# A change to a kernel

A Trainium2 kernel in raw Bass for eight cores. Each change is traced through the code before it is run; then its result is given, and at the end why.

## The inputs

The reference program's inputs, by name, type and shape, before any split over the cores:

~~~text
x: float32 [8, 256, 128]
ctx_1024: float32 [8, 256, 128]
g_xattn: float32 [4]
g_ffn: float32 [4]
L0_xattn_igate_kernel: float32 [384, 4]
L0_xattn_igate_bias: float32 [4]
L0_xattn_fgate_kernel: float32 [384, 4]
L0_xattn_fgate_bias: float32 [4]
L0_xattn_rms_scale: float32 [32]
L0_ffn_router_w: float32 [128, 8]
L0_ffn_w1: float32 [8, 128, 512]
L0_ffn_b1: float32 [8, 512]
L0_ffn_w2: float32 [8, 512, 128]
L0_ffn_b2: float32 [8, 128]
L0_ffn_gamma: float32 [8, 128]
L0_ffn_beta: float32 [8, 128]
L1_xattn_Wq: float32 [128, 128]
L1_xattn_Wk: float32 [128, 128]
L1_xattn_Wv: float32 [128, 128]
L1_ffn_router_w: float32 [32, 128]
L1_ffn_router_bias: float32 [32]
L1_ffn_gate_w: float32 [32, 128, 128]
L1_ffn_up_w: float32 [32, 128, 128]
L1_ffn_down_w: float32 [32, 128, 128]
L1_ffn_sgate_w: float32 [512, 128]
L1_ffn_sup_w: float32 [512, 128]
L1_ffn_sdown_w: float32 [128, 512]
L2_xattn_Wq: float32 [128, 128]
L2_xattn_Wkv: float32 [16, 128]
L2_xattn_Wc: float32 [128, 128]
L2_ffn_q_w: float32 [128, 128]
L2_ffn_q_b: float32 [128]
L2_ffn_k_w: float32 [128, 64]
L2_ffn_k_b: float32 [64]
L2_ffn_v_w: float32 [128, 64]
L2_ffn_v_b: float32 [64]
L2_ffn_o_w: float32 [128, 128]
L2_ffn_o_b: float32 [128]
L2_ffn_router_w: float32 [128, 8]
L2_ffn_router_b: float32 [8]
L2_ffn_w1: float32 [8, 128, 256]
L2_ffn_b1: float32 [8, 256]
L2_ffn_w2: float32 [8, 256, 128]
L2_ffn_b2: float32 [8, 128]
L3_xattn_Wq: float32 [128, 128]
L3_xattn_bq: float32 [128]
L3_xattn_Wk: float32 [128, 128]
L3_xattn_bk: float32 [128]
L3_xattn_Wv: float32 [128, 128]
L3_xattn_bv: float32 [128]
L3_ffn_gate_w: float32 [8, 128]
L3_ffn_lb_bias: float32 [8]
L3_ffn_w1: float32 [8, 128, 128]
L3_ffn_w2: float32 [8, 128, 128]
L3_ffn_cfc: float32 [128, 128]
L3_ffn_cproj: float32 [128, 128]
~~~

## The kernel

This version passes the check below. Parts that the changes do not touch are left out, as marked.

~~~python
from contextlib import ExitStack
import numpy as np
import concourse.bass as bass
from concourse import mybir
F32 = mybir.dt.float32
F16 = mybir.dt.float16
BF16 = mybir.dt.bfloat16
U32 = mybir.dt.uint32
ALU = mybir.AluOpType
ACT = mybir.ActivationFunctionType
X_AXIS = mybir.AxisListType.X
CORES = 8
P = 128
N, D = 256, 128
T = N // P
NHEAD = 16
BLK = 32
HG = P // BLK
GROUPS = NHEAD // HG
NEG = -1e30
BIG = 3e38
# ... lines 22 to 31 stand in the diff
    def __init__(self, sem):
        self.sem, self.n = sem, 0
    def inc(self, ins):
        ins.then_inc(self.sem, 1)
        self.n += 1
    def link(self, eng, ins):
        ins.then_inc(self.sem, 1)
        self.n += 1
        eng.wait_ge(self.sem, self.n)
class Ctx:
    pass
def ln_vector(nc, k, dve, i, prep=(), packs=()):
    st = k.dve_steps
    for t in range(T):
        st.link(dve, nc.vector.bn_stats(k.stats[:, t, :], k.x[:, t, :]))
        nc.vector.bn_aggr(k.mv[:, t, :], k.stats[:, t, :]).then_inc(k.ln_var, 1)
    for p in packs:
        p.vector(dve)
    for t in range(T):
        dve.wait_ge(k.ln_std, T * i + t + 1)
        st.link(dve, nc.vector.reciprocal(k.std[:, t:t + 1], k.std[:, t:t + 1]))
        nc.vector.tensor_scalar(k.xn[:, t, :], k.x[:, t, :], k.mv[:, t, 0:1], k.std[:, t:t + 1],
                                ALU.subtract, ALU.mult).then_inc(k.ln_xn, 1)
    for p in prep:
        p.vector(dve)
def ln_std(nc, k, act, i):
# ... lines 58 to 62 left out
def warm_up(nc, k, products, bank=5):
    for _ in range(products):
        nc.tensor.matmul(k.ps[:, bank, :], k.shift_zeros[:, 0:P], k.shift_zeros[:, :], start=True, stop=True)
def ln_tensor(nc, k, pe, i, prep=(), after=None):
# ... lines 67 to 70 left out
    if WARM[i]:
        warm_up(nc, k, WARM[i])
# ... lines 73 to 75 left out
    if WARM_TURNED[i]:
        warm_up(nc, k, WARM_TURNED[i])
# ... lines 78 to 85 left out
class Loads:
    def __init__(self, nc, k):
        self.k = k
        self.s = {n: k.sem("in_" + n) for n in ("x", "early", "ctx", "first", "first_rows", "consts", "l0f_aux", "l0f_dn", "l1x", "l1f_dn", "l2x",
# ... lines 90 to 132 left out
    def sync(self, nc, sp, attentions):
# ... lines 134 to 136 left out
        sp.dma_start(k.ctx[:, :, :], d["ctx"].rearrange("(t p) d -> p t d", p=P)).then_inc(self.s["ctx"], 16)
# ... lines 138 to 162 left out
def mlstm(nc, k, prep):
# ... lines 164 to 182 left out
    s_ctp, s_ctx, s_wkv, s_mask, s_g, s_a, s_abs, s_soft, s_top, s_em, s_ntop, s_tp, s_cols, s_v, s_st, s_lg, s_d, s_c, s_o, s_n, s_sq, s_ss, s_rs = [
        k.sem("l0x_" + n) for n in ("ctx_tp", "ctxT", "kv_gates", "mask", "gates", "a", "abs_f", "softplus", "m", "exp_m", "neg_top",
# ... lines 185 to 190 left out
    def tensor(pe):
        pe.wait_ge(k.s_fill, 1)
        warm_up(nc, k, WARM_UP)
        pe.wait_ge(L.s["early"], 16)
        pe.wait_ge(L.s["ctx"], 16)
        for t in range(T):
            ins = nc.tensor.transpose(k.ps[:, 5, t * P:(t + 1) * P], k.ctx[:, t, :], k.ident)
# ... lines 198 to 204 left out
        nc.tensor.matmul(gates, wg[:, 0, :], k.xnT[:, :], start=False, stop=True).then_inc(s_g, 1)
        def scores(r):
            hs = slice(HD * r, HD * (r + 1))
            st = k.ps[:, r, :]
            nc.tensor.matmul(st[:, 0:N], k.ctxT[hs, 0:P], k.xnT[hs, :], start=True, stop=True)
            nc.tensor.matmul(st[:, N:W3], k.ctxT[hs, P:N], k.xnT[hs, P:N], start=True, stop=True).then_inc(s_st, 1)
        def mask(r):
            nc.tensor.matmul(lg_bank(r)[:, 0:W3], k.identb[:, :], k.cmask[:, :], start=True, stop=False, skip_group_check=True)
        def log_decay(r):
            lg = lg_bank(r)
            sel = k.head_row[:, r * P:(r + 1) * P]
            nc.tensor.matmul(lg[:, 0:N], sel, rows, start=False, stop=False, skip_group_check=True)
            nc.tensor.matmul(lg[:, N:W3], sel, rows[:, P:N], start=False, stop=True, skip_group_check=True).then_inc(s_lg, 1)
        def weigh(r):
            pe.wait_ge(s_c, r + 1)
            c = cT[r % 2]
            nc.tensor.matmul(out[:, 0, r, :], c[:, 0:P], Vm[:, 0, r, :], start=True, stop=True)
            nc.tensor.matmul(out[:, 1, r, :], c[:, P:N], Vm[:, 0, r, :], start=True, stop=False)
            nc.tensor.matmul(out[:, 1, r, :], c[:, N:W3], Vm[:, 1, r, :], start=False, stop=True).then_inc(s_o, 1)
        def turn(i, src):
            for t in range(T):
                at = NH * (2 * i + t)
                ins = nc.tensor.transpose(cols_psum[:, at:at + NH], src[:, t * P:(t + 1) * P], k.ident[0:NH, 0:NH])
            ins.then_inc(s_tp, 1)
        for r in range(NH):
# ... lines 230 to 240 stand in the diff
        for r in range(1, NH):
            log_decay(r)
# ... lines 243 to 248 stand in the diff
            if r:
                warm_up(nc, k, 1, 4 + r)
        for p in prep:
            p.tensor(pe)
    def scalar(act):
        st = k.act_steps
        nc.scalar.preload_act_table_set("sqrt_and_others")
        act.wait_ge(k.s_eps, 1)
        ln_std(nc, k, act, 0)
        act.wait_ge(s_ctp, 1)
        nc.scalar.activation(k.ctxT[:, :], k.ps[:, 5, 0:N], ACT.Copy).then_inc(s_ctx, 1)
        ln_scalar(nc, k, act, 0)
        nc.scalar.preload_act_table_set("natural_log_exp_and_others")
        act.wait_ge(s_abs, 1)
        st.link(act, nc.scalar.activation(e1, e1, ACT.Exp))
        nc.scalar.activation(soft, e1, ACT.Ln, bias=1.0).then_inc(s_soft, 1)
        nc.scalar.preload_act_table_set("exp_and_others")
        nc.scalar.activation(k.tanh_g[:, :], k.g_all, ACT.Tanh).then_inc(k.s_tanh, 1)
        L.make_hi(nc, act, 0, scale=False)
        act.wait_ge(s_top, 1)
        nc.scalar.activation(em, m_, ACT.Exp, scale=-1.0).then_inc(s_em, 1)
        L.make_hi(nc, act, 1, scale=False)
        act.wait_ge(s_cols, 1)
        for r in range(NH):
            act.wait_ge(s_lg, r + 1)
# ... lines 274 to 277 left out
            nc.scalar.activation(dT[r % 2][:, N:W3], lg[:, N:W3], ACT.Exp, bias=aT[:, 1, r:r + 1]).then_inc(s_d, 1)
# ... lines 279 to 289 left out
    def pool(pool):
        pool.wait_ge(L.s["ctx"], 16)
        nc.gpsimd.tensor_copy(Vm[:, :, :, 0:HD], k.ctx[:, :, :].rearrange("p t (h e) -> p t h e", h=NH)).then_inc(s_v, 1)
    def vector(dve):
# ... lines 294 to 303 left out
        nc.vector.tensor_copy(k.cmask[:, :], k.mask).then_inc(s_mask, 1)
# ... lines 305 to 324 left out
        for r in range(NH):
            dve.wait_ge(s_st, r + 1)
            dve.wait_ge(s_d, r + 1)
# ... lines 328 to 351 left out
class Feed:
    def __init__(self, nc, k, tag, ln, E, K, kind, router, bias=None, guard=None):
# ... lines 354 to 360 left out
        self.raw, self.ex, self.mask, self.pm = [cut(192 + 64 * i, E) for i in range(4)]
# ... lines 362 to 398 left out
    def pick_vector(self, dve):
# ... lines 400 to 422 left out
        st.link(dve, nc.vector.tensor_tensor(self.mask, logits, self.left[:, :, 0:E], ALU.not_equal))
    def weigh_vector(self, dve, midway=None, scale=1.0):
# ... lines 425 to 428 left out
        if self.kind == "softmax_top":
            st.link(dve, nc.vector.scalar_tensor_tensor(pm, ex, 1.0, self.mask, ALU.add, ALU.mult))
# ... lines 431 to 437 left out
        if self.kind == "softmax_all":
            nc.vector.tensor_tensor(pm, ex, self.mask, ALU.mult)
# ... lines 440 to 442 left out
        else:
            st.link(dve, nc.vector.tensor_tensor(pm, ex, self.mask, ALU.mult))
# ... lines 445 to 792 left out
def values_copy(nc, k, a, bank):
    for t in range(T):
        ins = nc.scalar.activation(a.V[:, t, :, 0:a.dv], values_psum(k, a, bank, t), ACT.Copy)
    return ins
class ContextKeys:
# ... lines 798 to 815 left out
    def scalar(self, act):
# ... lines 817 to 829 left out
        else:
            ins = values_copy(nc, k, a, self.bank)
# ... lines 832 to 846 left out
class ContextChoice:
# ... lines 848 to 859 left out
    def keys(self):
        return self.kv[:, :, 0:8].unsqueeze(2).to_broadcast([P, T, HG, 8])
    def scalar(self, act):
# ... lines 863 to 865 left out
        for part in (0, 2):
            nc.scalar.activation(self.spread(part), self.keys(), ACT.Copy)
        nc.scalar.activation(k.Vc[:, :, 0, :], self.kv[:, :, 8:16], ACT.Copy).then_inc(self.s_hi, 1)
        nc.scalar.activation(k.choice[:, :], k.ps[:, self.banks[0], 0:N], ACT.Copy).then_inc(self.s_hi, 1)
    def vector(self, dve):
        nc, k = self.nc, self.k
        dve.wait_ge(self.s_hi, 1)
        nc.vector.tensor_tensor(self.spread(1), self.keys(), self.spread(0), ALU.subtract)
# ... lines 874 to 878 left out
class Attention:
    PLACED = 16 * NHEAD
    UNITS = 2 * GROUPS
    def __init__(self, nc, k, n, tag, ln, kd, dv, scale, w, K, V, in_sem, keys, bias=None, bias_v=None, done=None):
        self.done, self.after = done, None
        self.nc, self.k, self.n, self.tag, self.ln, self.kd, self.dv, self.scale = nc, k, n, tag, ln, kd, dv, scale
        self.w, self.K, self.V, self.in_sem, self.keys, self.bias, self.bias_v = w, K, V, in_sem, keys, bias, bias_v
        self.own, self.mqa = keys == "own", keys == "chosen"
        self.sign_q, self.sign_k = [k.signs[:, c:c + 1] for c in ((0, 1) if kd == 8 else (2, 3))]
        self.summed = () if self.own else (2, 3)
        self.s_sum = k.sem(f"{tag}_hi_summed_{n}")
        (self.s_pj, self.s_hi, self.s_prep, self.s_mx, self.s_rd, self.s_nm, self.s_mt, self.s_qa, self.s_st, self.s_ex,
         self.s_pv, self.s_ot, self.s_otp) = k.attention_sems
        self.b_pj = self.b_hi = self.b_prep = self.b_nm = self.b_mt = self.b_qa = self.b_pv = self.b_ot = GROUPS * n
        self.b_mx = self.b_rd = NHEAD * n
        self.b_st = self.b_ex = self.UNITS * n
        if bias is not None:
            self.s_sb, self.signed = k.sem(f"{tag}_signed_bias"), k.signed[:, 8 * (n % 2):8 * (n % 2) + 8]
        if keys == "ctx":
            self.key_sems = [k.sem(f"{tag}_keys_{n}") for n in ("projected", "hi", "packed", "placed")]
            self.s_place = self.key_sems[3]
        if self.own:
            self.s_v, self.s_vc = [k.sem(f"{tag}_values{x}") for x in ("", "_copied")]
        if self.mqa:
            self.select_sems()
        self.OT = [k.ps[:, 6 + g % 2, 0:N] for g in range(GROUPS)]
        self.OS = [k.PL_f32[:, g * N:(g + 1) * N] for g in range(GROUPS)]
        self.O = k.ps[:, 2:4, :].rearrange("p t (h e) -> p t h e", h=NHEAD)
        self.MT = [k.ps[:, b, N:N + P].bitcast(F16) for b in (6, 6, 7, 6)]
        self.mx = k.small[:, 0:16].rearrange("p (r t j) -> p r t j", r=2, t=T)
        self.rs = k.small[:, 16:16 + T * NHEAD].rearrange("p (t h) -> p t h", t=T)
        self.attn = k.attn[:, :, 0:NHEAD * dv].rearrange("p t (h e) -> p t h e", h=NHEAD)
    def head(self, j):
        return slice(BLK * j, BLK * (j + 1))
    def place_keys(self, nc, sp):
        k = self.k
        sp.wait_ge(k.s_fill, 3)
        for g in range(GROUPS):
            sp.wait_ge(self.key_sems[2], g // 2 + 1)
            for j in range(HG):
                sp.dma_start(k.KZ[self.head(j), g, j, :], self.K[self.head(j), g, :]).then_inc(self.s_place, 16)
    def rows(self, j):
        return self.head(j) if self.own else slice(0, P)
    def head_keys(self, g, j):
        return self.K[self.head(j), g, :] if self.own else self.k.KZ[:, 0 if self.mqa else g, j, :]
    def q_psum(self, g):
        return self.k.ps[:, (7, 5, 4, 7)[g], 0:N]
    def k_psum(self, g):
        return self.k.ps[:, (7, 5, 4, 7)[g], N:2 * N]
    def proj(self, pe, g):
# ... lines 929 to 936 stand in the diff
            ins = nc.tensor.matmul(self.k_psum(g), self.w["k"][:, g * P:(g + 1) * P], k.xnT[:, :], start=True, stop=True)
        ins.then_inc(self.s_pj, 1)
    def add_hi(self, pe, g):
        nc, k = self.nc, self.k
        pe.wait_ge(self.s_hi, self.b_hi + g + 1)
        ins = nc.tensor.matmul(self.q_psum(g), k.identh[:, :], k.hi[:, g, :], start=False, stop=True, skip_group_check=True)
# ... lines 943 to 951 stand in the diff
    def max_scores(self, pe, g, js):
        nc, k = self.nc, self.k
        pe.wait_ge(self.s_prep, self.b_prep + g + 1)
        if self.keys == "ctx" and g == 0 and js[0] == 0:
            pe.wait_ge(self.s_place, self.PLACED)
        for j in js:
            if 4 * g + j >= 2:
                pe.wait_ge(self.s_rd, self.b_rd + 4 * g + j - 1)
            for t in range(T):
                ins = nc.tensor.matmul(k.ps[:, j % 2, t * N:(t + 1) * N], k.Qs[self.rows(j), g, t * P:(t + 1) * P],
                                       self.head_keys(g, j), start=True, stop=True)
            ins.then_inc(self.s_mx, 1)
    def turn(self, pe, g):
        nc, k = self.nc, self.k
# ... lines 966 to 971 stand in the diff
            ins = nc.tensor.transpose(self.MT[g][:, t * P:(t + 1) * P], k.NM[:, g % 2, t, :], k.identh[:, :])
        ins.then_inc(self.s_mt, 1)
    def scores_T(self, pe, u):
        nc, k, g, hc = self.nc, self.k, u // 2, u % 2
        if hc == 0:
            pe.wait_ge(self.s_qa, self.b_qa + g + 1)
        if g:
            pe.wait_ge(self.s_ex, self.b_ex + u - 1)
        elif hc == 1:
            pe.wait_ge(self.s_prep, self.b_prep + 3)
        for t in range(T):
            for j in (2 * hc, 2 * hc + 1):
                ins = nc.tensor.matmul(k.ps[:, 2 + j, t * N:(t + 1) * N], self.head_keys(g, j)[:, t * P:(t + 1) * P],
                                       k.Qaug[self.rows(j), g % 2, :], start=True, stop=True)
        ins.then_inc(self.s_st, 1)
    def weigh(self, pe, g, parts=range(T)):
        nc, k = self.nc, self.k
        pe.wait_ge(self.s_ex, self.b_ex + 2 * g + 2)
        if g >= 2 and 0 in parts:
            pe.wait_ge(self.s_ot, self.b_ot + g - 1)
        at = 2 * (g % 2)
        probs = k.P32[:, at:at + 2, :].rearrange("p u (j s q) -> p (u j) s q", j=2, s=T)
        for s in parts:
            for j in range(HG):
                ins = nc.tensor.matmul(self.OT[g][self.head(j), :], self.V[:, s, 0 if self.mqa else HG * g + j, :], probs[:, j, s, :],
                                       start=(s == 0), stop=(s == T - 1))
        if T - 1 in parts:
            ins.then_inc(self.s_pv, 1)
    def turn_out(self, pe, g):
        nc, k = self.nc, self.k
        pe.wait_ge(self.s_ot, self.b_ot + g + 1)
        for t in range(T):
            ins = nc.tensor.transpose(k.ps[:, 2 + t, g * P:(g + 1) * P], self.OS[g][:, t * P:(t + 1) * P], k.ident)
        if g == GROUPS - 1:
            ins.then_inc(self.s_otp, 1)
    def tensor(self, pe):
        nc, k = self.nc, self.k
        pe.wait_ge(self.k.loads.s[self.in_sem], 16)
        pe.wait_ge(self.k.s_identh, 1)
        pe.wait_ge(self.k.ln_T, T * (self.ln + 1))
        if self.own:
            pe.wait_ge(self.k.s_fill, 4)
        if self.mqa:
            self.score_context(pe)
        for g in range(2 if self.keys == "ctx" else 3):
            self.proj(pe, g)
        if self.mqa:
            self.choose(pe)
# ... lines 1020 to 1029 stand in the diff
        if not self.own:
            self.add_hi(pe, 3)
        for g in range(GROUPS):
# ... lines 1033 to 1041 stand in the diff
                self.max_scores(pe, g + 2, (0,))
            self.scores_T(pe, 2 * g + 1)
            if g + 2 < GROUPS:
                self.max_scores(pe, g + 2, (1,))
            if 0 < g < GROUPS - 1:
                self.weigh(pe, g - 1, (1,))
        self.weigh(pe, GROUPS - 2)
        pe.wait_ge(self.s_ex, self.b_ex + self.UNITS - 1)
        for g in range(GROUPS - 2):
            self.turn_out(pe, g)
        self.weigh(pe, GROUPS - 1)
        for g in (GROUPS - 2, GROUPS - 1):
            self.turn_out(pe, g)
    def proj_hi(self, act, g):
        nc, k = self.nc, self.k
        act.wait_ge(self.s_pj, self.b_pj + g + 1)
        if self.bias is not None and g == 0:
            act.wait_ge(self.s_sb, 1)
        if self.bias is None and g in self.summed:
            ins = nc.scalar.activation(k.hi[:, g, :], self.q_psum(g), ACT.Identity, scale=self.sign_q)
        elif self.bias is None:
            ins = nc.scalar.activation(k.hi[:, g, :], self.q_psum(g), ACT.Copy)
        else:
            ins = nc.scalar.activation(k.hi[:, g, :], self.q_psum(g), ACT.Identity, bias=self.signed[:, g:g + 1], scale=self.sign_q)
        if self.own:
            if g >= 2:
                act.wait_ge(self.s_prep, self.b_prep + g - 1)
            ins = nc.scalar.activation(k.hi[:, 4 + g % 2, :], self.k_psum(g), ACT.Identity, bias=self.signed[:, 4 + g:5 + g], scale=self.sign_k)
        ins.then_inc(self.s_hi, 1)
    def pack_summed(self, act, g):
        nc, k = self.nc, self.k
        act.wait_ge(self.s_sum, self.summed.index(g) + 1)
        act.wait_ge(self.s_prep, self.b_prep + g)
        if self.bias is None:
            ins = nc.scalar.activation(k.Qs[:, g, :], self.q_psum(g), ACT.Copy)
        else:
            ins = nc.scalar.activation(k.Qs[:, g, :], self.q_psum(g), ACT.Identity, bias=self.bias[:, g:g + 1])
        ins.then_inc(self.s_prep, 1)
    def scalar(self, act):
        nc, k = self.nc, self.k
        for g in range(2 if self.keys == "ctx" else 3):
            self.proj_hi(act, g)
# ... lines 1084 to 1095 stand in the diff
            act.wait_ge(self.s_st, self.b_st + u + 1)
            if u >= 4:
                act.wait_ge(self.s_pv, self.b_pv + u // 2 - 1)
# ... lines 1099 to 1106 stand in the diff
        self.copy_out(act, 3)
        nc.scalar.preload_act_table_set("sqrt_and_others")
    def copy_out(self, act, g):
        act.wait_ge(self.s_pv, self.b_pv + g + 1)
        self.nc.scalar.activation(self.OS[g], self.OT[g], ACT.Copy).then_inc(self.s_ot, 1)
    def pack(self, dve, g):
        nc, k = self.nc, self.k
        dve.wait_ge(self.s_hi, self.b_hi + g + 1)
        if self.bias is None:
            ins = nc.vector.scalar_tensor_tensor(k.Qs[:, g, :], k.hi[:, g, :], self.sign_q, self.q_psum(g), ALU.mult, ALU.add)
        else:
            ins = nc.vector.scalar_tensor_tensor(k.Qs[:, g, :], self.q_psum(g), self.bias[:, g:g + 1], k.hi[:, g, :], ALU.add, ALU.add)
        if self.own:
            ins = nc.vector.scalar_tensor_tensor(self.K[:, g, :], self.k_psum(g), self.bias[:, 4 + g:5 + g],
                                                 k.hi[:, 4 + g % 2, :], ALU.add, ALU.add)
        if self.mqa and g == 0:
            for j in range(2, HG):
                ins = nc.vector.tensor_copy(k.KZ[self.head(j), 0, j, :], self.chosen_keys[self.head(j), :])
        ins.then_inc(self.s_prep, 1)
    def maxima(self, dve, g, js):
        nc, k = self.nc, self.k
        for j in js:
            dve.wait_ge(self.s_mx, self.b_mx + 4 * g + j + 1)
            if g >= 2 and j == 0:
                dve.wait_ge(self.s_nm, self.b_nm + g - 1)
            nc.vector.tensor_reduce(self.mx[:, g % 2, :, j], k.ps[:, j % 2, :].rearrange("p (t n) -> p t n", t=T), X_AXIS,
                                    ALU.max).then_inc(self.s_rd, 1)
    def shift_parts(self, g):
        nm = self.k.NM[:, g % 2, :, :].rearrange("p t (j r) -> p t j r", r=BLK)
        return nm[:, :, :, 0], nm[:, :, :, 1], self.mx[:, g % 2, :, :]
    def shifts_pool(self, pool, g):
# ... lines 1138 to 1145 left out
        nc.gpsimd.tensor_tensor(lo, whole, hi, ALU.subtract).then_inc(self.s_nm, 1)
    def shifts(self, dve, g):
# ... lines 1148 to 1150 left out
        dve.wait_ge(self.s_nm, self.b_nm + g)
        dve.wait_ge(self.s_mt, self.b_mt + g - 1)
        st.link(dve, nc.vector.tensor_scalar(hi, mx, -1.0 / SHIFT, None, ALU.mult))
        nc.vector.scalar_tensor_tensor(lo, mx, -1.0 / SHIFT, hi, ALU.mult, ALU.subtract).then_inc(self.s_nm, 1)
# ... lines 1155 to 1160 left out
    def vector(self, dve):
# ... lines 1162 to 1165 left out
        if self.own:
            self.maxima(dve, 0, (0, 1))
        self.pack(dve, 1)
        self.maxima(dve, 0, range(2 if self.own else 0, HG))
        for g in range(GROUPS - 1):
            ahead = 1 if self.own and g == 0 else 2
            if self.own and g == 0:
                self.pack(dve, 2)
            self.maxima(dve, g + 1, range(ahead))
            self.shift_q(dve, g)
            if self.own and g == 1:
                self.pack(dve, 3)
            self.maxima(dve, g + 1, range(ahead, HG))
        self.shifts(dve, GROUPS - 1)
        self.shift_q(dve, GROUPS - 1)
        dve.wait_ge(self.s_otp, self.n + 1)
        st.link(dve, nc.vector.reciprocal(self.rs, self.O[:, :, :, dv]))
        ins = nc.vector.tensor_tensor(self.attn, self.O[:, :, :, 0:dv], self.rs.unsqueeze(3).to_broadcast([P, T, NHEAD, dv]), ALU.mult)
        if self.done is not None:
            ins.then_inc(self.done, 1)
        else:
            st.link(dve, ins)
    def select_sems(self):
        k, tag = self.k, self.tag
        self.s_score, self.s_oh, self.s_ohtp, self.s_ohT, self.s_sel, self.s_chosen = [
            k.sem(f"{tag}_{x}") for x in ("context_scores", "onehot", "onehot_tp", "onehot_T", "selected", "chosen")]
        as_f16 = lambda u: k.P32[:, u, 0:N].bitcast(F16)
        self.oh = as_f16(0).rearrange("p (t m) -> p t m", t=T)
        self.ohT = as_f16(1).rearrange("p (m q) -> p m q", m=T)
        self.chosen_keys = k.ps[:, 1, 0:N]
        self.ohTp = k.ps[:, 6, 0:N].bitcast(F16)
    def score_context(self, pe):
        nc, k = self.nc, self.k
        for t in range(T):
# ... lines 1200 to 1210 stand in the diff
        ins.then_inc(self.s_sel, 1)
        for t in range(T):
            for m in range(T):
                for i in range(2):
# ... lines 1215 to 1220 stand in the diff
        act.wait_ge(self.s_ohtp, 1)
        nc.scalar.activation(k.P32[:, 1, 0:N].bitcast(F16), self.ohTp, ACT.Copy).then_inc(self.s_ohT, 1)
        act.wait_ge(self.s_sel, 1)
        for j in range(2):
            nc.scalar.activation(k.KZ[self.head(j), 0, j, :], self.chosen_keys[self.head(j), :], ACT.Copy)
        act.wait_ge(self.s_sel, 2)
        nc.scalar.activation(self.V[:, :, 0, 0:8], k.ps[:, 0, 0:T * 8].rearrange("p (t e) -> p t e", t=T),
                             ACT.Copy).then_inc(self.s_chosen, 1)
    def choice_vector(self, dve):
        nc, k, st = self.nc, self.k, self.k.dve_steps
        top = k.small[:, 64:80].rearrange("p (t j) -> p t j", t=T)
        idx = k.small[:, 80:96].rearrange("p (t j) -> p t j", t=T)
        idx_i = k.idx_i[:, :].rearrange("p (t j) -> p t j", t=T)
        for t in range(T):
            dve.wait_ge(self.s_score, t + 1)
            ins = nc.vector.max(top[:, t, :], k.ps[:, 2 + t, 0:N])
        st.link(dve, ins)
        for t in range(T):
            ins = nc.vector.max_index(idx_i[:, t, :], top[:, t, :], k.ps[:, 2 + t, 0:N])
        st.link(dve, ins)
        st.link(dve, nc.vector.tensor_copy(idx, idx_i))
        for t in range(T):
            ins = nc.vector.tensor_scalar(self.oh[:, t, :], k.iota, idx[:, t, 0:1], None, ALU.is_equal)
        ins.then_inc(self.s_oh, 1)
        dve.wait_ge(self.s_sel, 1)
def attention_stage(nc, k, a, add, prep=(), pieces=(), after=None):
    def tensor(pe):
        ln_tensor(nc, k, pe, a.ln, prep, after)
        a.tensor(pe)
    def scalar(act):
        ln_scalar(nc, k, act, a.ln, prep)
        a.scalar(act)
    def pool(pool):
        for g in range(GROUPS):
# ... lines 1255 to 1260 stand in the diff
        ln_vector(nc, k, dve, a.ln, prep)
        a.vector(dve)
        k.dve_steps.link(dve, nc.vector.scalar_tensor_tensor(k.x[:, :, :], k.attn[:, :, :], k.tanh_g[:, add:add + 1], k.x[:, :, :],
                                                             ALU.mult, ALU.add))
    return dict(tensor=tensor, scalar=scalar, gpsimd=pool, vector=vector)
def projected_attention_stage(nc, k, a, add, w_out, later, prep=()):
    s_at = a.done
    s_tp, s_T, s_o = [k.sem(f"{a.tag}_{n}") for n in ("attn_tp", "attn_T", "projected")]
    def tensor(pe):
        ln_tensor(nc, k, pe, a.ln, prep)
        a.tensor(pe)
        warm_up(nc, k, WARM_OUT[0])
        pe.wait_ge(s_at, 1)
        for t in range(T):
            ins = nc.tensor.transpose(k.ps[:, 0, t * P:(t + 1) * P], k.attn[:, t, :], k.ident)
        ins.then_inc(s_tp, 1)
        warm_up(nc, k, WARM_OUT[1])
        pe.wait_ge(s_T, 1)
        for t in range(T):
            ins = nc.tensor.matmul(k.ps[:, 1, t * P:(t + 1) * P], k.attnT[:, t * P:(t + 1) * P], w_out, start=True, stop=True)
        ins.then_inc(s_o, 1)
    def scalar(act):
        ln_scalar(nc, k, act, a.ln, prep)
        a.scalar(act)
        act.wait_ge(s_tp, 1)
        nc.scalar.activation(k.attnT[:, :], k.ps[:, 0, 0:N], ACT.Copy).then_inc(s_T, 1)
    def pool(pool):
        nc.gpsimd.memset(later.V[:, :, :, later.dv:later.dv + 1], 1.0)
        nc.gpsimd.memset(later.V[:, :, :, later.dv + 1:BLK], 0.0).then_inc(k.s_fill, 1)
        for g in range(GROUPS - 1):
            a.shifts_pool(pool, g)
    def vector(dve):
        ln_vector(nc, k, dve, a.ln, prep)
        a.vector(dve)
        dve.wait_ge(s_o, 1)
        k.dve_steps.link(dve, nc.vector.scalar_tensor_tensor(k.x[:, :, :], k.ps[:, 1, 0:N].rearrange("p (t d) -> p t d", t=T),
                                                             k.tanh_g[:, add:add + 1], k.x[:, :, :], ALU.mult, ALU.add))
    return dict(tensor=tensor, scalar=scalar, gpsimd=pool, vector=vector)
class Latent:
    def __init__(self, nc, k, a, w_out, b_out):
        self.nc, self.k, self.a, self.w_out, self.b_out = nc, k, a, w_out, b_out
        self.s_at = a.done
        self.s_tp, self.s_T, self.s_o, self.s_out = [k.sem(f"{a.tag}_{n}") for n in ("attn_tp", "attn_T", "projected", "tokens_T")]
        self.rows = NHEAD * a.dv
def latent_stage(nc, k, lat, g, prep=()):
    a, rows = lat.a, lat.rows
    def tensor(pe):
        ln_tensor(nc, k, pe, a.ln, prep)
        a.tensor(pe)
        warm_up(nc, k, WARM_OUT[0])
        pe.wait_ge(lat.s_at, 1)
        for t in range(T):
            ins = nc.tensor.transpose(k.ps[0:rows, 0, t * P:(t + 1) * P], k.attn[:, t, 0:rows], k.ident)
        ins.then_inc(lat.s_tp, 1)
# ... lines 1315 to 1320 stand in the diff
        a.scalar(act)
        act.wait_ge(lat.s_tp, 1)
        nc.scalar.activation(k.attnT[0:rows, :], k.ps[0:rows, 0, 0:N], ACT.Copy).then_inc(lat.s_T, 1)
        act.wait_ge(lat.s_o, 1)
        nc.scalar.activation(k.xh[:, :], k.ps[:, 1, 0:N], ACT.Identity, bias=lat.b_out).then_inc(g.f.s_xh, T)
        nc.scalar.activation(k.xnT[:, :], k.ps[:, 1, 0:N], ACT.Identity, bias=lat.b_out).then_inc(lat.s_out, 1)
        g.scalar(act)
    def pool(pool):
        for group in range(GROUPS - 1):
            a.shifts_pool(pool, group)
        g.pool(pool)
    def vector(dve):
        ln_vector(nc, k, dve, a.ln, prep)
        a.vector(dve)
        g.f.pads_vector(dve)
        dve.wait_ge(lat.s_out, 1)
        nc.vector.tensor_tensor(k.xl[:, :], k.xnT[:, :], k.xh[:, :], ALU.subtract).then_inc(g.f.s_xl, T)
        g.vector(dve)
    return dict(tensor=tensor, scalar=scalar, gpsimd=pool, vector=vector)
EARLY = dict(ident=P, gates=8, gate_w=3 * 36, gate_b=2)
FIRST = dict(rms=D, mask=N + P)
FIRST_ROWS = dict(head_row=4 * P)
CONSTS = dict(signs=4, shift=1, iota=N)
L1X = dict(q=512, k=512, v=D, router=32, router_b=32)
L2X = dict(q=512, kv=16, full=D, out=D)
L2M = dict(q=512, k=512, v=64, bias=8, bias_v=64, out=D, out_b=1, router=8, router_b=8, b1=16, b2=D)
# ... lines 1347 to 1354 left out
def program(nc, d, out):
    with ExitStack() as ctx:
        k = Ctx()
        k.d = d
        def sb(name, shape, dt=F32):
            return ctx.enter_context(nc.sbuf_tensor(name, shape, dt))
        k.sem = lambda name: ctx.enter_context(nc.semaphore(name))
        k.x, k.xn, k.ctx, k.attn = [sb(n, [P, T, D]) for n in ("x", "xn", "ctx", "attn")]
        k.xnT, k.ctxT, k.attnT = [sb(n, [P, N]) for n in ("xnT", "ctxT", "attnT")]
        k.xh, k.xl = sb("x_hi", [P, N], F16), sb("x_lo", [P, N], F16)
        k.stats, k.mv, k.std = sb("stats", [P, T, 6]), sb("mv", [P, T, 2]), sb("std", [P, T])
        k.early = sb("early", [P, sum(EARLY.values())])
        k.consts, k.ones = sb("consts", [P, sum(CONSTS.values())]), sb("ones", [1, P])
        k.Qs, k.hi = sb("Qs", [P, GROUPS, N], F16), sb("hi", [P, GROUPS + 2, N], F16)
        k.first = k.hi[:, :, :].rearrange("p g n -> p (g n)").bitcast(F32)[:, 0:sum(FIRST.values())]
        k.first_rows = k.Qs[:, :, :].rearrange("p g n -> p (g n)").bitcast(F32)[:, 0:sum(FIRST_ROWS.values())]
        e = {**views(k.early, EARLY), **views(k.consts, CONSTS), **views(k.first, FIRST), **views(k.first_rows, FIRST_ROWS)}
        k.ident, k.g_all, k.gate_w, k.gate_b, k.rms_w, k.mask, k.head_row = [e[n] for n in (
            "ident", "gates", "gate_w", "gate_b", "rms", "mask", "head_row")]
        k.signs, k.shift_rows, k.iota = e["signs"], e["shift"], e["iota"]
        k.identh = sb("identh", [P, P], F16)
        packs = dict(l1x=L1X, l2x=L2X, l2m=L2M, l3x=L3X)
        k.w = {n: sb("w_" + n, [P, sum(spec.values())]) for n, spec in packs.items()}
        w = {n: views(k.w[n], spec) for n, spec in packs.items()}
        k.aux = {"l0f": sb("l0f_aux", [P, L0F_AUX])}
        cols = {t: (d[t + "_up"].shape[1], d[t + "_dn"].shape[1]) for t in ("l0f", "l1f", "l2f", "l3f")}
        k.w_hi, k.w_lo = [sb(n, [P, cols["l0f"][0] + cols["l1f"][0]], F16) for n in ("w_hi", "w_lo")]
        downs = sb("w_down", [P, cols["l0f"][1] + cols["l1f"][1]])
        k.up_at, k.dn, at = {}, {}, [0, 0]
        for t in ("l0f", "l1f"):
            k.up_at[t], k.dn[t] = at[0], downs[:, at[1]:at[1] + cols[t][1]]
            at = [at[0] + cols[t][0], at[1] + cols[t][1]]
        at = [0, 0]
        for t in ("l2f", "l3f"):
            k.up_at[t], k.dn[t] = at[0], downs[:, at[1]:at[1] + cols[t][1]]
            at = [at[0] + cols[t][0], at[1] + cols[t][1]]
        k.ring = sb("ring", [P, RING, PIECE])
        k.KZ, context_keys = sb("KZ", [P, GROUPS, HG, N], F16), sb("K", [P, GROUPS, N], F16)
        k.Qaug, k.NM = sb("Qaug", [P, 2, N], F16), sb("NM", [P, 2, T, P], F16)
        k.choice, k.Kc, k.Vc = sb("choice", [P, N]), sb("Kc", [P, T, P], F16), sb("Vc", [P, T, 2, 8], F16)
# ... lines 1395 to 1401 stand in the diff
        k.G, k.GTf = sb("G", [P, T, 32]), sb("GTf", [8, N])
        k.misc, k.small, k.idx_i = sb("misc", [P, 480]), sb("small", [P, 128]), sb("idx_i", [P, T * 8], U32)
        k.cmask = k.Qaug[:, :, :].rearrange("p r n -> p (r n)").bitcast(BF16)[:, 0:N + P]
        k.identb, k.tanh_g, k.mhalf = sb("identb", [P, P], BF16), sb("tanh_g", [P, 8]), sb("minus_half", [P, 8])
        k.norm_eps = k.mhalf[:, 7:8]
        k.shift_down, k.shift_whole = [sb(n, [P, T, HG]) for n in ("shift_down", "shift_whole")]
        k.ln_eps, k.tanh_mix = sb("ln_eps", [P, 1]), sb("tanh_mix", [P, 1])
        k.ps = ctx.enter_context(nc.psum_tensor("ps", [P, 8, 512], F32))
        k.ln_var, k.ln_std, k.ln_xn, k.ln_tp, k.ln_T = [k.sem("ln_" + n) for n in ("var", "std", "xn", "tp", "T")]
        k.s_fill, k.s_tanh, k.s_eps, k.s_identh = [k.sem(n) for n in ("fill", "tanh", "eps", "identh")]
        k.l0f_downs, k.s_done, k.s_stored = k.sem("l0f_down"), k.sem("x_done"), k.sem("stored")
        k.dve_steps, k.act_steps, k.pool_steps = [Steps(k.sem(n)) for n in ("dve_steps", "act_steps", "pool_steps")]
        k.feed_sems = [k.sem("feed_" + n) for n in ("x_hi", "x_lo", "logits", "exp_arg", "exp", "gates")]
        k.attention_sems = [k.sem("att_" + n) for n in ("proj", "proj_hi", "packed", "max_scores", "maxima", "shifts", "turned",
                                                        "q_shifted", "scores_T", "probs", "weighed", "out_copied", "out_turned")]
        k.loads = Loads(nc, k)
        pairs = lambda a, b: [(e, e + 1) for e in range(a, b, 2)]
        l1, l2, l3 = [k.loads.first[t] for t in ("l1f", "l2f", "l3f")]
        att = [Attention(nc, k, 0, "l1x", 2, 8, 8, float(1 / np.sqrt(8.0)), w["l1x"], context_keys, V8, "l1x", "ctx"),
               Attention(nc, k, 1, "l2x", 4, 8, 8, float(1 / np.sqrt(8.0)), w["l2x"], None, V1, "l2x", "chosen", done=k.sem("l2x_attn")),
               Attention(nc, k, 2, "l2m", 5, 4, 4, 0.5, w["l2m"], own_keys, V4, "l2m", "own", bias=w["l2m"]["bias"],
                         bias_v=w["l2m"]["bias_v"], done=k.sem("l2m_attn")),
               Attention(nc, k, 3, "l3x", 6, 8, 8, float(1 / np.sqrt(128.0)), w["l3x"], context_keys, V8, "l3x", "ctx", bias=w["l3x"]["bias"],
                         bias_v=w["l3x"]["bias_v"])]
        att[3].after = att[0]
# ... lines 1427 to 1440 left out
                  projected_attention_stage(nc, k, att[1], 4, w["l2x"]["out"], att[2], late[1:2]),
                  latent_stage(nc, k, latent, gated[1], late[2:3]), attention_stage(nc, k, att[3], 6), gated_stage(nc, k, 7, gated[2])]
        with nc.Block() as block:
            @block.sync
            def _(sp):
                k.loads.sync(nc, sp, att)
                for t in range(T):
                    sp.wait_ge(k.s_done, t + 1)
                    sp.dma_start(out[t * P:(t + 1) * P, :], k.x[:, t, :]).then_inc(k.s_stored, 16)
                sp.wait_ge(k.s_stored, 16 * T)
            @block.tensor
            def _(pe):
                for stage in stages:
                    stage["tensor"](pe)
            @block.scalar
            def _(act):
                for stage in stages:
                    stage["scalar"](act)
            @block.vector
            def _(dve):
                for stage in stages:
                    stage["vector"](dve)
            @block.gpsimd
            def _(pool):
                nc.gpsimd.memset(k.first_rows, 0.0)
# ... lines 1466 to 1471 stand in the diff
                nc.gpsimd.memset(k.shift_down[:, :, :], -1.0 / SHIFT)
                nc.gpsimd.memset(k.Kc[:, :, :].rearrange("p t n -> p (t n)").bitcast(F32), 0.0)
                for V, dv in ((V8, 8), (V1, 8)):
                    nc.gpsimd.memset(V[:, :, :, dv:dv + 1], 1.0)
                    nc.gpsimd.memset(V[:, :, :, dv + 1:BLK], 0.0)
                Vm = k.P32[:, 2, 0:T * 4 * 33].rearrange("p (t h e) -> p t h e", t=T, h=4)
                nc.gpsimd.memset(Vm[:, :, :, 32:33], 1.0).then_inc(k.s_fill, 1)
                pool.wait_ge(k.s_fill, 2)
                nc.gpsimd.memset(k.Kc[:, :, :].rearrange("p t (j r) -> p (t j) r", r=BLK)[:, :, 0:2], SHIFT)
                nc.gpsimd.memset(k.KZ[:, :, :, :].rearrange("p g j n -> p (g j n)").bitcast(F32), 0.0).then_inc(k.s_fill, 1)
                for stage in stages:
                    stage["gpsimd"](pool)
def joined(spec, parts):
    a = np.zeros((P, sum(spec.values())), np.float32)
    at = 0
    for name, width in spec.items():
        part = parts[name]
        a[0:part.shape[0], at:at + width] = part
        at += width
    return a
def layouts(i):
    o = {}
    f = lambda a: np.ascontiguousarray(a, dtype=np.float32)
    spread = lambda a: np.repeat(f(a).reshape(1, -1), P, 0)
    hidden_cols = lambda a: f(a).reshape(-1, P).T
    def blocks(a, kd):
        a = f(a).reshape(a.shape[0], -1, kd)
        z = np.zeros(a.shape[:2] + (BLK,), np.float32)
# ... lines 1500 to 1504 left out
    gate_w, gate_b = np.zeros((P, 3, 36), np.float32), np.zeros((P, 2), np.float32)
# ... lines 1506 to 1510 left out
    head_row = np.zeros((4, 4, P), np.float32)
    head_row[np.arange(4), np.arange(4)] = 1.0
    row = np.arange(P) % BLK
    signs = np.zeros((P, 4), np.float32)
# ... lines 1515 to 1519 left out
    o["first"] = joined(FIRST, dict(
        rms=np.repeat(np.tile(f(i["L0_xattn_rms_scale"]), 4).reshape(1, D), P, 0),
        mask=np.concatenate([tri, np.zeros((P, P)), tri], 1)))
# ... lines 1523 to 1554 left out
def kernel(**inputs):
# ... lines 1556 to 1559 left out
    tokens = {"x": np.asarray(inputs["x"]), "ctx": np.asarray(inputs["ctx_1024"])}
# ... lines 1561 to 1569 left out
~~~

## The check

Each version is built for the chip and then run in the instruction-level simulator with its race detector on. The run must end, and the outputs must be finite and agree with the reference within bounds. A version can fail by a data race, a semaphore race, a deadlock, NaN or inf, wrong values, a read of memory that it has not written, or a refusal by the build. The simulator fills memory that was never written with NaN and refuses most reads of bytes that still belong to an earlier tile.

## Change 1, to the kernel above

~~~diff
--- before.py
+++ after.py
@@ -22,10 +22,14 @@
 LN_EPS = 1e-5
 SHIFT = 1024.0
 W_SCALE = 64.0
-WARM = (0, 8, 9, 8, 7, 2, 8, 12)
+WARM = (0, 8, 15, 8, 7, 6, 8, 12)
 WARM_TURNED = (0, 3, 2, 3, 2, 2, 2, 3)
-WARM_OUT = (4, 1)
+WARM_OUT = (4, 2)
+WARM_LATENT = 5
+WARM_CHOICE = (5, 4, 6)
+WARM_MIX = (4, 3, 3)
 WARM_UP = 8
+WARM_OWN = 2
 PIECE = 1024
 RING = 4
 class Steps:
@@ -230,11 +234,14 @@
             scores(r)
         warm_up(nc, k, 8, 4)
         pe.wait_ge(s_mask, 1)
-        for r in (0, 1, 3):
+        for r in (0, 1):
             mask(r)
+        warm_up(nc, k, WARM_MIX[0], 7)
         pe.wait_ge(s_a, 1)
         mask(2)
         turn(0, a_)
+        warm_up(nc, k, WARM_MIX[1], 7)
+        mask(3)
         pe.wait_ge(L.s["first_rows"], 16)
         pe.wait_ge(s_ntop, 1)
         log_decay(0)
@@ -243,6 +250,8 @@
         pe.wait_ge(s_em, 1)
         pe.wait_ge(s_cols, 1)
         turn(1, em)
+        pe.wait_ge(s_d, 1)
+        warm_up(nc, k, WARM_MIX[2], 4)
         pe.wait_ge(s_v, 1)
         for r in range(NH):
             weigh(r)
@@ -929,8 +938,6 @@
         nc, k = self.nc, self.k
         if g == 3:
             pe.wait_ge(self.s_prep, self.b_prep + 1)
-            if self.own:
-                pe.wait_ge(self.s_vc, 1)
         ins = nc.tensor.matmul(self.q_psum(g), self.w["q"][:, g * P:(g + 1) * P], k.xnT[:, :], start=True,
                                stop=g not in self.summed, skip_group_check=True)
         if self.own:
@@ -943,9 +950,8 @@
         ins.then_inc(self.s_sum, 1)
     def own_values(self, pe):
         nc, k, nv = self.nc, self.k, NHEAD * self.dv
-        pe.wait_ge(self.s_prep, self.b_prep + 1)
-        for t in range(T):
-            out = k.ps[:, 7, t * P:t * P + nv]
+        for t in range(T):
+            out = k.ps[:, 6, t * P:t * P + nv]
             nc.tensor.matmul(out, k.xnT[:, t * P:(t + 1) * P], self.w["v"][:, 0:nv], start=True, stop=False)
             ins = nc.tensor.matmul(out, k.ones[0:1, :], self.bias_v[0:1, 0:nv], start=False, stop=True)
         ins.then_inc(self.s_v, 1)
@@ -966,6 +972,8 @@
         pe.wait_ge(self.s_nm, self.b_nm + g + 1)
         if g:
             pe.wait_ge(self.s_qa, self.b_qa + g)
+        if g == 0 and self.own:
+            pe.wait_ge(self.s_vc, 1)
         if g == 3:
             pe.wait_ge(self.s_ot, self.b_ot + 1)
         for t in range(T):
@@ -1020,10 +1028,11 @@
         self.max_scores(pe, 0, (0, 1))
         if self.keys == "ctx":
             self.proj(pe, 2)
+        if self.own:
+            self.proj(pe, 3)
+            self.own_values(pe)
         self.max_scores(pe, 0, (2, 3))
-        if self.own:
-            self.own_values(pe)
-        else:
+        if not self.own:
             self.add_hi(pe, 2)
             self.proj(pe, 3)
         self.max_scores(pe, 1, (0, 1))
@@ -1033,9 +1042,11 @@
             self.turn(pe, g)
             if g + 1 < GROUPS:
                 self.max_scores(pe, g + 1, (2, 3))
+            if self.own and g + 1 < GROUPS:
+                if g:
+                    pe.wait_ge(self.s_ex, self.b_ex + 2 * g - 1)
+                warm_up(nc, k, WARM_OWN, 2)
             self.scores_T(pe, 2 * g)
-            if self.own and g == 0:
-                self.proj(pe, 3)
             if 0 < g < GROUPS - 1:
                 self.weigh(pe, g - 1, (0,))
             if g + 2 < GROUPS:
@@ -1084,12 +1095,11 @@
         nc.scalar.preload_act_table_set("exp_and_others")
         if self.mqa:
             self.choice_scalar(act)
+        for g in range(2 if self.keys == "ctx" else 3, GROUPS):
+            self.proj_hi(act, g)
         if self.own:
             act.wait_ge(self.s_v, 1)
-            values_copy(nc, k, self, 7).then_inc(self.s_vc, 1)
-        for g in range(2 if self.keys == "ctx" else 3, GROUPS):
-            if not (self.own and g == 3):
-                self.proj_hi(act, g)
+            values_copy(nc, k, self, 6).then_inc(self.s_vc, 1)
         for g in self.summed:
             self.pack_summed(act, g)
         for u in range(self.UNITS):
@@ -1099,8 +1109,6 @@
             hc = u % 2
             s = k.ps[:, 2 + 2 * hc:4 + 2 * hc, :].rearrange("p a b -> p (a b)")
             nc.scalar.activation(k.P32[:, u % 4, :], s, ACT.Exp, scale=self.scale).then_inc(self.s_ex, 1)
-            if self.own and u == 1:
-                self.proj_hi(act, 3)
             if u in (3, 5):
                 self.copy_out(act, u // 2 - 1)
         self.copy_out(act, 2)
@@ -1200,11 +1208,13 @@
             nc.tensor.matmul(k.ps[:, 2 + t, 0:N], k.xnT[:, t * P:(t + 1) * P], k.choice[:, :], start=True, stop=True).then_inc(self.s_score, 1)
     def choose(self, pe):
         nc, k = self.nc, self.k
+        warm_up(nc, k, WARM_CHOICE[0], 6)
         pe.wait_ge(self.s_oh, 1)
         for m in range(T):
             for t in range(T):
                 ins = nc.tensor.transpose(self.ohTp[:, m * N + t * P:m * N + (t + 1) * P], self.oh[:, t, m * P:(m + 1) * P], k.identh[:, :])
         ins.then_inc(self.s_ohtp, 1)
+        warm_up(nc, k, WARM_CHOICE[1], 2)
         pe.wait_ge(self.s_ohT, 1)
         for m in range(T):
             ins = nc.tensor.matmul(self.chosen_keys, k.Kc[:, m, :], self.ohT[:, m, :], start=(m == 0), stop=(m == T - 1))
@@ -1215,6 +1225,7 @@
                     ins = nc.tensor.matmul(k.ps[:, 0, t * 8:(t + 1) * 8], self.ohT[:, m, t * P:(t + 1) * P], k.Vc[:, m, i, :],
                                            start=(m == 0 and i == 0), stop=(m == T - 1 and i == 1))
         ins.then_inc(self.s_sel, 1)
+        warm_up(nc, k, WARM_CHOICE[2], 2)
         pe.wait_ge(self.s_chosen, 1)
     def choice_scalar(self, act):
         nc, k = self.nc, self.k
@@ -1255,6 +1266,8 @@
             if g < GROUPS - 1:
                 a.shifts_pool(pool, g)
             if pieces:
+                if g == GROUPS - 1:
+                    pool.wait_ge(a.s_nm, a.b_nm + GROUPS)
                 for i in range(3 * g, 3 * g + 3):
                     k.loads.make_lo(nc, pool, pieces[i // 4], i % 4, 4)
     def vector(dve):
@@ -1315,6 +1328,7 @@
         warm_up(nc, k, WARM_OUT[1])
         pe.wait_ge(lat.s_T, 1)
         nc.tensor.matmul(k.ps[:, 1, 0:N], lat.w_out[0:rows, :], k.attnT[0:rows, :], start=True, stop=True).then_inc(lat.s_o, 1)
+        warm_up(nc, k, WARM_LATENT)
         g.tensor(pe)
     def scalar(act):
         ln_scalar(nc, k, act, a.ln, prep)
@@ -1395,7 +1409,7 @@
         V8, V1 = sb("V8", [P, T, NHEAD, BLK]), sb("V1", [P, T, 1, BLK])
         k.P32, k.PH, k.PL = sb("P32", [P, 4, 1024]), sb("PH", [P, 4, 1024], F16), sb("PL", [P, 4, 1024], F16)
         own_keys = k.PL[:, 2:3, :].rearrange("p a (g n) -> p (a g) n", g=GROUPS)
-        k.shift_zeros = k.NM[:, :, :, :].rearrange("p r t n -> p (r t n)")
+        k.shift_zeros = sb("zeros", [P, 4 * P], F16)[:, :]
         k.PH_f32, k.PL_f32 = [b[:, :, :].rearrange("p a b -> p (a b)").bitcast(F32) for b in (k.PH, k.PL)]
         V4 = k.PH_f32[:, 4 * N:8 * N].rearrange("p (t h e) -> p t h e", t=T, h=NHEAD)
         k.signed = sb("signed", [P, 16])
@@ -1466,6 +1480,7 @@
                 nc.gpsimd.memset(k.ln_eps[:, :], LN_EPS).then_inc(k.s_eps, 1)
                 nc.gpsimd.memset(k.PH_f32[:, N:2 * N], 0.0)
                 nc.gpsimd.memset(k.shift_zeros.bitcast(F32), 0.0).then_inc(k.s_fill, 1)
+                nc.gpsimd.memset(k.NM[:, :, :, :].rearrange("p r t n -> p (r t n)").bitcast(F32), 0.0)
                 nc.gpsimd.memset(k.ones[:, :], 1.0)
                 nc.gpsimd.memset(k.mhalf[:, 0:T], -0.5)
                 nc.gpsimd.memset(k.norm_eps, 1e-6)
~~~

### Trace

1. Inventory, in diff order.
 - Constants: WARM and WARM_OUT counts, plus new WARM_LATENT, WARM_CHOICE, WARM_MIX and WARM_OWN.
 - mlstm tensor: `mask(3)` moves behind `s_a`, `mask(2)` and `turn(0, a_)`; warm-ups on bank 7 (twice) and bank 4 (behind `s_d`).
 - `proj`: the `s_vc` wait goes. `own_values`: the `s_prep` wait goes, bank 7 becomes 6.
 - `turn`: `s_vc` wait for own, g = 0.
 - Attention tensor: own `proj(3)` and `own_values` move ahead of `max_scores(0, (2, 3))`; WARM_OWN on bank 2.
 - Attention scalar: own `proj_hi(3)` precedes `values_copy` (bank 6).
 - `choose`: warm-ups on banks 6, 2, 2.
 - Pool: wait on `s_nm` before the last three `make_lo` calls.
 - Latent: warm-up on bank 5.
 - `shift_zeros` becomes its own [128, 512] F16 buffer; NM gets its own memset.

2. Zeros and NM. Every warm-up reads `k.shift_zeros`. Its memset carries the first `s_fill` increment, and PE starts with `pe.wait_ge(k.s_fill, 1)`, so the new name is written first. The bitcast is 256 F32 words, the whole buffer. NM's memset now follows that increment. Who orders it with later NM accesses? Pool later issues the Vm memset with `then_inc(k.s_fill, 1)` and waits for 2. Each Pool core serves its own partitions in order, so that completion on all eight cores covers the NM memset. Pool's shifts come after; DVE's group-3 shift waits for `s_nm`; PE's `turn` does too. Warm-ups no longer read an NM that shifts are rewriting. Growth is 1 KiB per partition; the total has unseen terms.

3. mlstm, bank 7. The tail loop warms bank 4 + r only after `s_c >= r+1`, which points to `lg_bank(r)` = 4 + r, though its line is left out. The first warm-up on 7 stands where `mask(3)` stood, so it meets no new reader. The second comes before the moved `mask(3)`, whose start=True resets the bits and overwrites 0:384. Does either warm-up erase the columns that `turn(0, a_)` wrote? If they lay in a logit bank, the transpose, a `first_mm` write, would have cleared the mask's bits in the passing order and `log_decay` would overwrite the mask. So those columns lie outside banks 4 to 7. `log_decay(3)` still follows `mask(3)`.

4. mlstm, bank 4. `pe.wait_ge(s_d, 1)` means that the second Exp of r = 0 has finished, and the first precedes it on strict-FIFO ScalarE. Could it hang? `log_decay(0)` has been issued and `s_cols` has already been awaited by PE; ScalarE's r = 0 needs just these. The bank is dead afterwards, and `weigh(0)` comes after the warm-ups. No cycle.

5. Own attention, n = 2, `proj(3)`. q and k use bank 7, as group 0 did. `proj(3)` waits `s_prep >= 9`, pack(0), which itself waited for ScalarE's hi copy: both readers are done. ScalarE's `proj_hi(3)` waits `s_pj >= 12` and `s_prep >= 10`, so slot hi[5] has been read by pack(1). DVE order is pack(0), maxima(0, 0..1), pack(1); none needs `proj_hi(3)`. PE issues both head-0/1 maxima matmuls before `proj(3)`. No cycle.

6. Bank 7 now holds group 3 longer. Is it overwritten before pack(3)? The next writer is `turn(2)` in columns 256:384, inside k_psum(3). It needs `s_nm >= 11`, the shifts of group 2, which need its maxima. DVE places heads 2 and 3 of group 2 after pack(3). The exact wait in `shifts_pool` is left out, but its input `mx` needs all four heads. OT[1] in bank 7 starts in trip g = 2, behind `turn(2)`. Pack(3) is therefore finished.

7. `own_values` in bank 6, columns 0:64 and 128:192. It lost its wait, but it follows `max_scores(0, (0, 1))`, which waits `s_prep >= 9`; DVE and ScalarE are by then past the previous stage and the prep work. Within the bank, each t is a closed start/stop pair. The next writer is `turn(0)` in MT[0], bank 6 columns 256:384; it waits `s_vc >= 1`, incremented by the last values copy. `weigh(0)` reads V behind the same wait. ScalarE's copy awaits `s_v`, already issued without depending on `turn(0)`. The removed wait in `proj` guarded values in bank 7, which no longer live there.

8. WARM_OWN, bank 2. Trip 0: previous readers belong to earlier stages. Trip 1: waits `s_ex >= 17`, unit 0, the last reader of banks 2 and 3. Trip 2: waits `s_ex >= 19`, unit 2. These equal the bounds of the following `scores_T(2g)`, so no later event is demanded. g = 3 has none, and `turn_out` comes after the loop.

9. `choose`. The bank 2 warm-ups come after `s_oh >= 1`; DVE linked `max_index` before making `oh`, so the scores are consumed. The third lot precedes `scores_T`. The bank 6 warm-ups come before the `s_oh` wait, where the old first write to bank 6 came after it. ScalarE's `proj_hi` reads 7, 5 and 4; DVE's max reads 2 and 3. Attention 0's MT[3] and OT[2] are long consumed. A reader from this stage's prep (`late[1:2]`) on DVE would be unordered, but its banks are left out. The printed lines show none.

10. Latent bank 5. After the projection into bank 1, ScalarE reads bank 1 and DVE works on SBUF copies. q_psum(1) and `scores_T` data in bank 5 were consumed before `s_at`. `g.tensor` writes later. WARM_OUT uses the same bank.

11. Pool wait. Attention 0: `s_nm` gets 1 to 3 from Pool, 4 from DVE's `shifts(3)`, which first waits for `s_nm >= 3`. Pool waits for 4 after its own three, so no circle on that semaphore. Does `shifts(3)` need the parts made for i = 9 to 11? Its inputs are maxima(3) and `s_mt`; key placement was needed back at group 0, ahead of even the old position of these parts. PE, ScalarE and DVE in the printed attention wait for no low part.

12. Weighing. No printed line gives a fault. The riskiest new access is `own_values` in bank 6 beside MT[0], closed by `pe.wait_ge(self.s_vc, 1)` in `turn`; the longer stay of group 3 in bank 7 is closed by pack(3) standing before maxima(2, 2..3). What remains open is an unseen prep reader of bank 6 at `choose`. The forecast is that the version passes.

Verdict before the run: it passes the check (chance of passing: 82 in 100).

### Result

The version passed the check. It also gave the right result on a Trainium2 chip.

## Why change 1 passed

A near version failed with a data race:

~~~text
RaceCondition: Single-core race (core 0)
WRITE(NM) without proper synchronization with prior op READ(NM) which is PE instruction #919, but this WRITE is only synchronized with PE instructions through #917.
Prior Instruction I-1380 :  PE Matmult out=[dt.float32@ps_set+1024:[[4096, 128], [1, 512]]] in=[dt.float16@NM_set:[[512, 128], [1, 512]], dt.float16@NM_set:[[512, 128], [1, 128]]] start_tensor_calc=True stop_tensor_calc=True tile_size=(128, 128) tile_position=(0, 0) 
[cut]
~~~

From that version to this one:

~~~diff
--- before.py
+++ after.py
@@ -1410,5 +1410,5 @@
         k.P32, k.PH, k.PL = sb("P32", [P, 4, 1024]), sb("PH", [P, 4, 1024], F16), sb("PL", [P, 4, 1024], F16)
         own_keys = k.PL[:, 2:3, :].rearrange("p a (g n) -> p (a g) n", g=GROUPS)
-        k.shift_zeros = k.NM[:, :, :, :].rearrange("p r t n -> p (r t n)")
+        k.shift_zeros = sb("zeros", [P, 4 * P], F16)[:, :]
         k.PH_f32, k.PL_f32 = [b[:, :, :].rearrange("p a b -> p (a b)").bitcast(F32) for b in (k.PH, k.PL)]
         V4 = k.PH_f32[:, 4 * N:8 * N].rearrange("p (t h e) -> p t h e", t=T, h=NHEAD)
@@ -1481,4 +1481,5 @@
                 nc.gpsimd.memset(k.PH_f32[:, N:2 * N], 0.0)
                 nc.gpsimd.memset(k.shift_zeros.bitcast(F32), 0.0).then_inc(k.s_fill, 1)
+                nc.gpsimd.memset(k.NM[:, :, :, :].rearrange("p r t n -> p (r t n)").bitcast(F32), 0.0)
                 nc.gpsimd.memset(k.ones[:, :], 1.0)
                 nc.gpsimd.memset(k.mhalf[:, 0:T], -0.5)
~~~

The easiest place to break is the SBUF operand of the new `warm_up(nc, k, WARM_OWN, 2)`, which the line `k.shift_zeros = sb("zeros", [P, 4 * P], F16)[:, :]` keeps right.

Each warm-up matmul reads all of `k.shift_zeros`. In the near version that name was NM, 512 F16 columns. The message's output offset is 1024 in a tensor of 512-column banks, so it is bank 2. The likely reader is WARM_OWN: its two matmuls directly follow `self.max_scores(pe, g + 1, (2, 3))`. The shift for group g + 1 needs those scores, through `s_mx` and the maxima, and no printed wait makes it wait for anything issued after them; the waits inside `shifts_pool` are left out. That fits "through #917" and a read at #919, the second of two warm-ups. The bank-2 lots in `choose` fit less well, because every head of group 0 is scored after them. The message does not name the writer or the trip.

The rule comes from the message and the code: a later writer must wait for the last reader, and a wait on an earlier matmul does not cover a later one.

In this version only `turn` among the printed PE lines reads NM. `zeros` is filled before the first `s_fill` count. NM has its own memset ahead of the Vm memset whose count Pool awaits with `pool.wait_ge(k.s_fill, 2)`.

The trace in hindsight. The forecast was right. Step 2 decided it with "Warm-ups no longer read an NM that shifts are rewriting", though it ran no trip, and step 8 tested only PSUM bank 2 for WARM_OWN. Step 12 ranked `own_values` in bank 6 as the riskiest access; the near run points to the warm-up operand instead.

Recounted for n = 2: `s_prep` 9 and 10, `s_pj` 12, `s_nm` 11, `s_ex` 17 and 19.

Step 3 inferred the place of `cols_psum` and `lg_bank`. Step 4 relied on unseen Exp lines, step 6 on the unseen wait in `shifts_pool`, and step 9 left a prep reader of bank 6 open. The pass shows that none of these fails in the simulator. The correct chip result covers only that run.

To carry over. When dummy matmuls are added, check their SBUF operand as well as their PSUM bank. If the operand aliases a working buffer, find a wait from each later writer to the last dummy matmul, not merely to the real matmul before it.
